# A change to a kernel

A Trainium2 kernel in raw Bass. Each change is traced through the code before it is run; then its result is given, and at the end why.

## The kernel

This version passes the check below. Parts that the changes do not touch are left out, as marked.

~~~python
import itertools
import numpy as np
import concourse.bass as bass
from concourse import mybir
F32 = mybir.dt.float32
BF16 = mybir.dt.bfloat16
I32 = mybir.dt.int32
ALU = mybir.AluOpType
ACT = mybir.ActivationFunctionType
AX_X = mybir.AxisListType.X
P = 128
D = 128
# ... lines 13 to 15 left out
STEP = 4
# ... lines 17 to 23 left out
def wide(ap, n):
    return ap.unsqueeze(len(ap.shape)).to_broadcast([*ap.shape, n])
def across(ap, n):
    return ap.unsqueeze(1).to_broadcast([ap.shape[0], n, *ap.shape[1:]])
# ... lines 28 to 79 left out
class Machine:
    def __init__(self, nc, args, N, G, NB):
        self.nc, self.args, self.N, self.G, self.NB = nc, args, N, G, NB
        self.T = CHUNKS * G
        self.F = G * P
        self.NT = -(-(-(-(N + 1) // P)) // NB) * NB
        self.NP = self.NT * P
        self.NI = self.NT // NB
        self.E = E = EDGES if 0 <= CHUNKS * G * P - EDGES < CHUNKS * P else CHUNKS * G * P
        self.GP = padded_groups(E, self.NT)
        self.TP = self.GP * CHUNKS
        self.TPC = -(-self.TP // P) * P
        assert self.TP >= self.T
        def dram(name, shape, dt=F32):
            return nc.dram_tensor(name, shape, dt).ap()
        T, NP = self.T, self.NP
        self.rec_by_src = dram("rec_by_src", (2 * P * self.TP + P, SREC), I32)
        self.x_now = dram("x_now", (NP, D))
        self.t_ssrc = dram("t_ssrc", (NP, H))
        self.t_own = dram("t_own", (NP, H))
        self.t_gat = dram("t_gat", (NP, D + 3 * H))
        self.t_kv = dram("t_kv", (NP, 2 * D))
        self.t_xl = dram("t_xl", (NP, D))
        self.t_h3 = dram("t_h3", (NP, D))
# ... lines 104 to 114 stand in the diff
        self.src_slots = dram("src_slots", (P, TPC), I32)
        self.cut_slots = dram("cut_slots", (P, TPC))
        sb = nc.alloc_sbuf_tensor
        self.ps = nc.alloc_psum_tensor("ps", [P, 8, 512], F32)
        self.ident = sb("ident", [P, P], F32)
        self.ident16 = sb("ident16", [P, P], BF16)
        self.lane = sb("lane", [P, 1], F32)
        self.column = sb("column", [P, P], F32)
# ... lines 123 to 128 stand in the diff
def padded_groups(E, NT):
    tiles = (E + NT * (P - 1)) // P
    return -(-tiles // (2 * CHUNKS)) * 2
BY_SRC, BY_DST = 0, 1
class stage:
    def __init__(self, m, name):
        self.m, self.name = m, name
    def __enter__(self):
        self.guard = self.m.nc.cleanup_on_exit()
        self.guard.__enter__()
        return self
    def __exit__(self, *a):
        self.guard.__exit__(*a)
        self.m.nc.all_engine_barrier()
    def sem(self, name):
        return self.m.nc.alloc_semaphore(f"{self.name}_{name}")
    def sems(self, name, n=SLOTS):
        return [self.sem(f"{name}{b}") for b in range(n)]
    def sb(self, name, shape, dt=F32):
        return self.m.nc.alloc_sbuf_tensor(f"{self.name}_{name}", shape, dt)
def ahead(b, g, n, last):
    if last and b + n >= SLOTS:
        return None
    return (b + n) % SLOTS, g + (b + n) // SLOTS
# ... lines 153 to 174 left out
def count_edges(m, which, first_ranks):
    nc, T, NT, ps = m.nc, m.T, m.NT, m.ps
    U = 16
    field = 0 if which == BY_SRC else 1
    with stage(m, f"count{which}") as s:
        rec = s.sb("rec", [P, T, 2], I32)
        hi_i = s.sb("hi_i", [P, T], I32)
# ... lines 182 to 188 left out
        hist, last, before = (s.sb(n, [P, P]) for n in ("hist", "last", "before"))
# ... lines 190 to 196 left out
        with nc.Block() as block:
            @block.sync
            def _(sp):
                sp.dma_start(rec[:].rearrange("p t c -> p (t c)"), m.args["rec_by_dst"]).then_inc(rec_in, 16)
            @block.vector
            def _(dve):
# ... lines 203 to 207 left out
                ch.link(dve.tensor_copy(idf[:], rec[:, :, field]))
                ch.link(dve.tensor_scalar(hi_i[:], rec[:, :, field], 7, None, ALU.logical_shift_right))
# ... lines 210 to 213 left out
                with dve.Fori(0, turns) as c:
                    for k in range(2):
                        dve.wait_ge(hots_used, c * 2 + k + 1)
                        at = bass.ds(c * (2 * U) + k * U, U)
# ... lines 218 to 248 left out
def count_windows(m, which):
    nc, T, NT, ps = m.nc, m.T, m.NT, m.ps
# ... lines 251 to 253 left out
    with stage(m, f"countwin{which}") as s:
        rec = s.sb("rec", [P, T, 2], I32)
        hi_i = s.sb("hi_i", [P, T], I32)
# ... lines 257 to 260 left out
        before, by_row, own = (s.sb(n, [P, P]) for n in ("before", "by_row", "own"))
# ... lines 262 to 265 left out
        with nc.Block() as block:
            @block.sync
            def _(sp):
                sp.dma_start(rec[:].rearrange("p t c -> p (t c)"), m.args["rec_by_dst"]).then_inc(rec_in, 16)
# ... lines 270 to 276 left out
            def _(dve):
# ... lines 278 to 282 left out
                ch.link(dve.tensor_scalar(hi_i[:], rec[:, :, field], 7, None, ALU.logical_shift_right))
# ... lines 284 to 287 left out
                with dve.Fori(1, turns) as c:
                    for k in range(2):
                        dve.wait_ge(hots_used, c * 2 + k - 1)
                        dve.tensor_tensor(hot_hi[:, k], node16[:], across(hi16[:, bass.ds(c * (2 * U) + k * U, U)], NT),
# ... lines 292 to 297 left out
                ch.link(dve.tensor_tensor(own[:, 0:NT], by_row[:, 0:NT], m.ident[:, 0:NT], ALU.mult))
                ch.link(dve.tensor_reduce(m.win_cnt[:, which, 0:1], own[:, 0:NT], AX_X, ALU.add))
                dve.sem_inc(total_ready, 1)
                dve.wait_ge(ahead_ready, 1)
                ch.link(dve.tensor_copy(m.win_cnt[0:NT, which, 1:2], ps[0:NT, 5, 0:1]))
            @block.tensor
            def _(pe):
                pe.wait_ge(ones_ready, 1)
                def add_up(k, first, last):
                    for n, (a, z) in enumerate(cuts):
                        ins = pe.matmul(ps[:, n, 0:(z - a) * U], ones16[:],
                                        hot_hi[:, k, a:z, :].rearrange("p w u -> p (w u)"), start=first, stop=last)
                    return ins
                pe.wait_ge(hots_ready, 1)
                add_up(0, True, False).then_inc(hots_used, 1)
                pe.wait_ge(hots_ready, 2)
                add_up(1, False, False).then_inc(hots_used, 1)
                with pe.Fori(1, turns - 1) as c:
                    for k in range(2):
                        pe.wait_ge(hots_ready, c * 2 + k + 1)
                        add_up(k, False, False).then_inc(hots_used, 1)
                pe.wait_ge(hots_ready, turns * 2 - 1)
                add_up(0, False, False).then_inc(hots_used, 1)
                pe.wait_ge(hots_ready, turns * 2)
                add_up(1, False, True).then_inc(counted, 1)
# ... lines 323 to 336 stand in the diff
    GS = P // CHUNKS
    with stage(m, "natural") as s:
        rec = s.sb("rec", [P, T, 2], I32)
# ... lines 340 to 346 stand in the diff
        rec_in, ends_ready, fields_ready, turned, kept = (s.sem(n) for n in (
            "rec_in", "ends_ready", "fields_ready", "turned", "kept"))
        chain, ends_out = s.sem("chain"), s.sem("ends_out")
        stored = s.sems("stored", 2)
        with nc.Block() as block:
            @block.sync
            def _(sp):
                sp.dma_start(rec[:].rearrange("p t c -> p (t c)"), m.args["rec_by_dst"]).then_inc(rec_in, 16)
                sp.dma_start(weight[:], m.args["edge_weight"]).then_inc(rec_in, 16)
                sp.wait_ge(none_ready, 1)
                for n in range(8):
                    sp.dma_start(m.rec_by_src[0:P * m.TP, :].rearrange("(p t) c -> p (t c)", p=P)[
                        :, n * (m.TP // 8 * SREC):(n + 1) * (m.TP // 8 * SREC)],
                        none[:].rearrange("p t c -> p (t c)")).then_inc(none_out, 16)
                sp.wait_ge(ends_ready, 1)
                sp.dma_start(m.attr_rows[:, T * P:T * P + P], pad[:]).then_inc(ends_out, 16)
                sp.dma_start(m.rec_rows[0:1, :], ends[:, 0, :]).then_inc(ends_out, 16)
                for i in range(NS):
                    n = min(P, T - i * P) // CHUNKS
                    sp.wait_ge(kept, i + 1)
                    for g in range(n):
                        at = m.rec_rows[1:1 + T * P, :].rearrange("(j g p) c -> j g (p c)", g=G, p=P)[:, i * GS + g]
                        sp.dma_start(at, rows[g * CHUNKS:(g + 1) * CHUNKS, i % 2].rearrange("p s c -> p (s c)")
# ... lines 370 to 377 stand in the diff
            def _(pe):
                pe.wait_ge(fields_ready, 1)
                for i in range(NS):
                    n = min(P, T - i * P)
                    if i >= 2:
                        pe.wait_ge(kept, i - 1)
                    for c in range(2):
                        pe.transpose(ps[0:n, i % 2, c * P:(c + 1) * P], fields[:, c, i * P:i * P + n], m.ident[:])
                    pe.transpose(ps[0:n, i % 2, 2 * P:3 * P], weight[:, i * P:i * P + n], m.ident[:]
                                 ).then_inc(turned, 1)
            @block.vector
            def _(dve):
                ch = Chain(dve, chain)
                ch.link(dve.memset(none[:], 0))
                dve.memset(none[:, :, 1:2], m.N).then_inc(none_ready, 1)
                ch.link(dve.memset(rows[:], 0))
# ... lines 394 to 400 stand in the diff
                    n = min(P, T - i * P)
                    dve.wait_ge(turned, i + 1)
                    if i >= 2:
                        dve.wait_ge(stored[i % 2], 16 * sum(min(P, T - k * P) // CHUNKS for k in range(i % 2, i, 2)))
                    dve.tensor_copy(rows[0:n, i % 2, :, 2].bitcast(F32), ps[0:n, i % 2, 2 * P:3 * P])
                    dve.tensor_copy(rows[0:n, i % 2, :, 0:2].rearrange("p s c -> p c s"),
                                    ps[0:n, i % 2, 0:2 * P].rearrange("p (c s) -> p c s", c=2)).then_inc(kept, 1)
def padded_tiles(m, which, next_rank=None):
    nc, NT, TPC, ps = m.nc, m.NT, m.TPC, m.ps
    NS = TPC // P
    with stage(m, f"tiles{which}") as s:
        first, cnt, need, ends, shift = (s.sb(n, [P, 1]) for n in ("first", "cnt", "need", "ends", "shift"))
        need_i = s.sb("need_i", [P, 1], I32)
        upto = s.sb("upto", [P, P])
        two = s.sb("two", [P, 2])
        tile_no = s.sb("tile_no", [P, TPC])
        tile_col = s.sb("tile_col", [P, NS])
        past = s.sb("past", [P, TPC])
        win, row = s.sb("win", [P, NS]), s.sb("row", [P, NS])
        win_i, row_i = s.sb("win_i", [P, NS], I32), s.sb("row_i", [P, NS], I32)
        numbered, chain, need_ready, ended, past_ready, looked, out_ready, stored = (s.sem(n) for n in (
            "numbered", "chain", "need_ready", "ended", "past_ready", "looked", "out_ready", "stored"))
        with nc.Block() as block:
            @block.gpsimd
            def _(pool):
                pool.iota(tile_no[:], [[1, TPC]], base=0, channel_multiplier=0,
# ... lines 427 to 430 left out
            def _(dve):
                ch = Chain(dve, chain)
                w = slice(0, NT)
                ch.link(dve.tensor_scalar(first[w], m.win_cnt[w, which, 1:2], float(m.E), None, ALU.min))
                ch.link(dve.tensor_tensor(cnt[w], m.win_cnt[w, which, 0:1], m.win_cnt[w, which, 1:2], ALU.add))
                ch.link(dve.tensor_scalar(cnt[w], cnt[w], float(m.E), None, ALU.min))
                ch.link(dve.tensor_tensor(cnt[w], cnt[w], first[w], ALU.subtract))
# ... lines 438 to 446 left out
                ch.link(dve.tensor_copy(ends[w], ps[0:NT, 0, 0:1]))
                dve.wait_ge(numbered, 2)
                dve.tensor_scalar(past[w], tile_no[w], ends[w, 0:1], None, ALU.is_ge).then_inc(past_ready, 1)
                if next_rank is not None:
                    ch.link(dve.tensor_tensor(shift[w], ends[w], need[w], ALU.subtract))
# ... lines 452 to 457 left out
                ch.link(dve.scalar_tensor_tensor(row[:], tile_col[:], float(P), got[:, :, 1], ALU.mult, ALU.add))
                ch.link(dve.tensor_scalar(row[:], row[:], float(m.E), None, ALU.min))
                ch.link(dve.tensor_copy(win_i[:], win[:]))
                dve.tensor_copy(row_i[:], row[:]).then_inc(out_ready, 1)
# ... lines 462 to 472 left out
            def _(sp):
                sp.wait_ge(out_ready, 1)
                sp.dma_start(m.tile_win[which].rearrange("(i p) c -> p i c", p=P), win_i[:].unsqueeze(2),
# ... lines 476 to 479 left out
                sp.dma_start(m.tile_row.rearrange("(i p) c -> p i c", p=P), row_i[:].unsqueeze(2),
                             allow_slow_non_contiguous=True).then_inc(stored, 16)
                sp.wait_ge(stored, 32)
def padded_slots(m):
    nc, TPC, ps = m.nc, m.TPC, m.ps
    NS = TPC // P
    with stage(m, "slots") as s:
        rec = s.sb("rec", [P, NS, RUN * 4], I32)
        win_i = s.sb("win_i", [P, NS], I32)
        base = s.sb("base", [P, NS])
        dst = s.sb("dst", [P, NS, RUN])
        place = s.sb("place", [P, NS, P])
        place16 = s.sb("place16", [P, NS, P], BF16)
        flag = s.sb("flag", [P, NS, P + 1])
        rows = s.sb("rows", [P, NS, 4, P], BF16)
        scanned = s.sb("scanned", [P, 2, NS, P])
        zero = s.sb("zero", [P, P])
        open_ends = s.sb("open_ends", [P, 2, NS])
        srcf, cutf = s.sb("srcf", [P, NS, P]), s.sb("cutf", [P, NS, P])
        src_i = s.sb("src_i", [P, TPC], I32)
        cut, whole = s.sb("cut", [P, TPC]), s.sb("whole", [P, TPC])
        moved, chain, turned_src, turned_cut, kept, half_ready, cut_ready, rows_ready, done = (s.sem(n) for n in (
            "moved", "chain", "turned_src", "turned_cut", "kept", "half_ready", "cut_ready", "rows_ready", "done"))
        cuts_ready, stored = s.sem("cuts_ready"), s.sem("stored")
        with nc.Block() as block:
            @block.sync
# ... lines 506 to 512 stand in the diff
                             rows[:].rearrange("p i k c -> p i (k c)")).then_inc(stored, 16)
                for k in range(2):
                    sp.dma_start(m.open_tiles[BY_DST][k].rearrange("(i p) -> p i", p=P).unsqueeze(2),
                                 open_ends[:, k, :].unsqueeze(2), allow_slow_non_contiguous=True).then_inc(stored, 16)
                sp.wait_ge(kept, NS)
                sp.dma_start(m.src_slots, src_i[:]).then_inc(stored, 16)
                sp.wait_ge(cuts_ready, 1)
                sp.dma_start(m.cut_slots, cut[:]).then_inc(stored, 16)
                sp.wait_ge(stored, 16 * 6)
            @block.tensor
            def _(pe):
                pe.wait_ge(done, 1)
                for i in range(NS):
                    if i >= 2:
                        pe.wait_ge(kept, i - 1)
                    pe.transpose(ps[:, i % 2, 0:P], srcf[:, i, :], m.ident[:]).then_inc(turned_src, 1)
                    pe.transpose(ps[:, 2 + i % 2, 0:P], cutf[:, i, :], m.ident[:]).then_inc(turned_cut, 1)
            @block.scalar
            def _(act):
                act.wait_ge(half_ready, 1)
                act.activation(cut[:], cut[:], ACT.Sin, scale=PI).then_inc(cut_ready, 1)
            @block.vector
            def _(dve):
                ch = Chain(dve, chain)
                ch.link(dve.memset(zero[:], 0.0))
                dve.wait_ge(moved, 32)
                ch.link(dve.tensor_copy(base[:], win_i[:]))
                ch.link(dve.tensor_copy(dst[:], rec[:].rearrange("p i (r c) -> p i r c", c=4)[:, :, :, 1]))
                dve.tensor_copy(srcf[:], rec[:].rearrange("p i (r c) -> p i r c", c=4)[:, :, 1:P + 1, 0])
                dve.tensor_copy(cutf[:], rec[:].rearrange("p i (r c) -> p i r c", c=4)[:, :, 1:P + 1, 2].bitcast(F32)
# ... lines 543 to 546 left out
                ch.link(dve.tensor_tensor(flag[:], dst[:, :, 1:RUN], dst[:, :, 0:RUN - 1], ALU.not_equal))
# ... lines 548 to 572 left out
def src_run_slots(m):
    nc, TP, TPC, ps = m.nc, m.TP, m.TPC, m.ps
    NS = TPC // P
    W = P + 2
    with stage(m, "srcslots") as s:
        rec = s.sb("rec", [P, TP, SREC], I32)
        node = s.sb("node", [P, TPC + 2])
        win_i = s.sb("win_i", [P, NS], I32)
# ... lines 581 to 588 left out
        moved, chain, nodes_ready, turned, kept, rows_ready, stored = (s.sem(n) for n in (
            "moved", "chain", "nodes_ready", "turned", "kept", "rows_ready", "stored"))
        with nc.Block() as block:
            @block.sync
            def _(sp):
                sp.dma_start(rec[:].rearrange("p t c -> p (t c)"),
                             m.rec_by_src[0:P * TP, :].rearrange("(p t) c -> p (t c)", p=P)).then_inc(moved, 16)
                sp.dma_start(win_i[:].unsqueeze(2), m.tile_win[BY_SRC].rearrange("(i p) c -> p i c", p=P),
                             allow_slow_non_contiguous=True).then_inc(moved, 16)
# ... lines 598 to 601 left out
                for k in range(2):
                    sp.dma_start(m.open_tiles[BY_SRC][k].rearrange("(i p) -> p i", p=P).unsqueeze(2),
                                 open_ends[:, k, :].unsqueeze(2), allow_slow_non_contiguous=True).then_inc(stored, 16)
# ... lines 605 to 617 left out
            def _(dve):
# ... lines 619 to 621 left out
                dve.wait_ge(moved, 32)
                dve.tensor_copy(node[:, 1:1 + TP], rec[:, :, 0]).then_inc(nodes_ready, 1)
# ... lines 624 to 635 left out
                    dve.tensor_tensor_scan(scanned[:, 0, i, :], zero[:], flag[:, i, 0:P], 0.0, ALU.add, ALU.min)
                    last = dve.tensor_tensor_scan(scanned[:, 1, i, ::-1], zero[:], flag[:, i, P:0:-1], 0.0,
                                                  ALU.add, ALU.min)
                ch.link(last)
                dve.tensor_copy(rows[:, :, 2, :], scanned[:, 0])
                dve.tensor_copy(rows[:, :, 3, :], scanned[:, 1])
                dve.tensor_copy(open_ends[:, 0, :], scanned[:, 0, :, P - 1])
                dve.tensor_copy(open_ends[:, 1, :], scanned[:, 1, :, 0]).then_inc(rows_ready, 1)
def sort_by_src(m, next_rank):
    nc, T, G, NT, ps = m.nc, m.T, m.G, m.NT, m.ps
    with stage(m, "sort") as s:
        rec = s.sb("rec", [P, T, 2], I32)
        hi_i = s.sb("hi_i", [P, T], I32)
        idf, hi, lo = (s.sb(n, [P, T]) for n in ("idf", "hi", "lo"))
        id_now = s.sb("id_now", [P, 2, STEP])
        earlier = s.sb("earlier", [P, STEP * P])
        weight = s.sb("weight", [P, 2, CHUNKS * H])
        hot_hi = s.sb("hot_hi", [P, 2, STEP, NT], BF16)
        hot_lo = s.sb("hot_lo", [P, 2, STEP, P], BF16)
        hiT = s.sb("hiT", [P, 2, STEP * P])
        same = s.sb("same", [P, 2 * STEP, STEP * P])
        part = s.sb("part", [P, 2, CHUNKS])
        rank = s.sb("rank", [P, CHUNKS])
        rank_i, tile_i = s.sb("rank_i", [P, CHUNKS], I32), s.sb("tile_i", [P, CHUNKS], I32)
# ... lines 660 to 666 stand in the diff
        (hots_ready, rows_ready, hiT_ready, hiT_kept, looked_up, counted, next_ready, picked, places_ready,
         weights_ready) = (s.sem(n) for n in (
             "hots_ready", "rows_ready", "hiT_ready", "hiT_kept", "looked_up", "counted", "next_ready",
             "picked", "places_ready", "weights_ready"))
        def steps(g, last):
            for b in range(SLOTS):
                yield b, g * SLOTS + b, not (last and b == SLOTS - 1)
        with nc.Block() as block:
            @block.sync
            def _(sp):
                sp.dma_start(rec[:].rearrange("p t c -> p (t c)"), m.args["rec_by_dst"]).then_inc(rec_in, 16)
                def turn(g, par, first, last):
# ... lines 679 to 691 stand in the diff
                    hold(pool, weights_ready, g + 1, spare)
                    hold(pool, places_ready, g + 1, spare)
                    for t in range(CHUNKS):
                        pool.indirect_dma_start(
                            out=m.rec_by_src,
                            out_offset=bass.IndirectOffsetOnAxis(ap=pos_i[:, par, t:t + 1], axis=0),
                            in_=rec_out[:, par, t, :], in_offset=None).then_inc(sent[par], 16)
                pairs_ahead(pool, G, turn)
                for par in range(2):
                    pool.wait_ge(sent[par], 16 * CHUNKS * ((G + 1 - par) // 2))
            @block.scalar
            def _(act):
                def keep_hiT(b, k):
                    act.wait_ge(hiT_ready, k + 1)
                    act.activation(hiT[0:NT, b % 2, :], ps[0:NT, 2 + b % 2, :], ACT.Copy).then_inc(hiT_kept, 1)
                def turn(g, par, first, last):
                    if first:
                        keep_hiT(0, 0)
                    for b, k, more in steps(g, last):
                        act.wait_ge(counted, k + 1)
                        act.activation(next_rank[0:NT, :], ps[0:NT, 5, 0:P], ACT.Copy).then_inc(next_ready, 1)
                        if more:
                            keep_hiT(b + 1, k + 1)
                    until(act, sent[par], (g - par) * (8 * CHUNKS))
# ... lines 716 to 718 left out
                pairs_ahead(act, G, turn)
            @block.tensor
            def _(pe):
# ... lines 722 to 733 left out
                def turn(g, par, first, last):
                    if first:
                        turn_ids(0, 0, True)
                    for b, k, more in steps(g, last):
                        pe.wait_ge(hiT_kept, k + 1)
                        if not (first and b == 0):
                            pe.wait_ge(next_ready, k)
                        if not (first and b < 2):
# ... lines 742 to 752 left out
                        if more:
                            turn_ids(b + 1, k + 1, first and b < 1)
                pairs_ahead(pe, G, turn)
            @block.vector
            def _(dve):
                ch = Chain(dve, chain)
                dve.memset(row[:], 0).then_inc(row_clear, 1)
                dve.wait_ge(rec_in, 16)
                ch.link(dve.tensor_copy(idf[:], rec[:, :, 0]))
                ch.link(dve.tensor_scalar(hi_i[:], rec[:, :, 0], 7, None, ALU.logical_shift_right))
# ... lines 763 to 766 left out
                ch.link(dve.tensor_scalar(rec[:, :, 0], rec[:, :, 0], 1.0, None, ALU.add))
                def hots(b, k, early):
                    if not early:
                        dve.wait_ge(counted, k - 1)
                    at = bass.ds(k * STEP, STEP)
# ... lines 772 to 776 left out
                def turn(g, par, first, last):
                    ch.turn(g)
                    if first:
                        hots(0, 0, True)
                    for b, k, more in steps(g, last):
                        if more:
                            hots(b + 1, k + 1, first and b < 1)
# ... lines 784 to 804 left out
                    dve.tensor_scalar(spare_row[:], idf[:, bass.ds(g * CHUNKS, CHUNKS)], float(m.N), float(P * m.TP),
                                      ALU.is_ge, ALU.mult)
                    ch.link(dve.scalar_tensor_tensor(pos[:], pos[:], float(m.TP), tile_no[:], ALU.mult, ALU.add))
                    until(dve, sent[par], (g - par) * (8 * CHUNKS))
                    ch.link(take(dve, rec_out[:, par, :, 0:2], rec[:, bass.ds(g * CHUNKS, CHUNKS), :]))
                    dve.tensor_tensor(pos_i[:, par], pos[:], spare_row[:], ALU.add).then_inc(places_ready, 1)
                pairs_ahead(dve, G, turn)
# ... lines 812 to 831 left out
def tile_values(m, eng, at, top):
    _, values = m.nc.values_load_multi_w_load_instructions(
        at, engines=(eng.engine,), min_val=0, max_val=top,
# ... lines 835 to 839 left out
def soft_pass(m, name, kind, which, own3, acc, att=None):
    nc, NT, ps = m.nc, m.NT, m.ps
    K = m.TP // STEP
# ... lines 843 to 846 left out
    with stage(m, name) as s:
        field = SREC if attn else 1
        rec = s.sb("rec", [P, 2, CHUNKS, field], I32)
        win_pe, win_dve = s.sb("win_pe", [1, 2, CHUNKS], I32), s.sb("win_dve", [1, 2, CHUNKS], I32)
# ... lines 851 to 868 left out
        ends = s.sb("ends", [P, 2, CHUNKS])
# ... lines 870 to 881 left out
        (hot_ready, expanded, turned, selected, edge_ready, low_ready, scored, score_kept, scanned, ends_ready, linked,
         chained, links_ready, back, merged, diff_ready, weighed, mark_ready, weights_turned, weights_ready, msg_ready,
         summed, added, fading, faded, shared, attr_ready, attr_turned) = (s.sem(n) for n in (
             "hot_ready", "expanded", "turned", "selected", "edge_ready", "low_ready", "scored", "score_kept",
             "scanned", "ends_ready", "linked", "chained", "links_ready", "back", "merged", "diff_ready", "weighed",
# ... lines 887 to 897 left out
        with nc.Block() as blk:
            @blk.sync
            def _(sp):
                if att is not None:
                    sp.dma_start(att_col[:], att.unsqueeze(1)).then_inc(const_in, 16)
                def group_in(q, par, first):
                    for b in range(SLOTS):
                        if not first:
# ... lines 906 to 908 left out
                    if attn:
                        until_then(sp, attr_ready, q - 1, spare)
                        source = m.rec_by_src[0:P * m.TP, :].rearrange("(p t) c -> p (t c)", p=P)
                    else:
                        source = m.src_slots
                    sp.dma_start(rec[:, par].rearrange("p t c -> p (t c)"),
                                 source[:, bass.ds(q * (CHUNKS * field), CHUNKS * field)]).then_inc(rec_in[par], 16)
                    sp.dma_start(win_pe[:, par, :],
                                 m.tile_win[which][bass.ds(q * CHUNKS, CHUNKS), :].rearrange("t c -> c t")
                                 ).then_inc(win_pe_in[par], 16)
                def step(g, k, i, has):
# ... lines 920 to 922 left out
                    if has(k, 0):
                        until_then(sp, hot_ready, k - SLOTS + 1, spare)
                        sp.dma_start(place[:, i % SLOTS, :],
                                     m.place_rows[which][bass.ds(k * STEP, STEP), :].rearrange("t e -> (t e)")
                                     .unsqueeze(0).to_broadcast([P, STEP * P])).then_inc(place_in[i % SLOTS], 16)
                    if i % SLOTS == SLOTS - 1 and has(k, 0):
# ... lines 929 to 931 left out
                        at = bass.ds(q * CHUNKS, CHUNKS)
                        sp.dma_start(flags[:, par].rearrange("p k e -> p (k e)"),
                                     m.flag_rows[which][at, :].unsqueeze(1).to_broadcast([CHUNKS, H, 4 * P])
                                     ).then_inc(flags_in[par], 16)
                        sp.dma_start(opened[:, par], m.open_tiles[which][:, at].unsqueeze(0)
                                     .to_broadcast([H, 2, CHUNKS])).then_inc(flags_in[par], 16)
                    if i % SLOTS == SLOTS - 1 and has(k, -SLOTS):
                        until_then(sp, added, (q - 2) * CHUNKS, spare)
                        sp.dma_start(win_dve[:, 1 - par, :],
                                     m.tile_win[which][bass.ds((q - 1) * CHUNKS, CHUNKS), :].rearrange("t c -> c t")
# ... lines 942 to 944 left out
            def _(pool):
                def step(g, k, i, has):
# ... lines 947 to 949 left out
                    for t in range(STEP):
                        other = rec[:, i // SLOTS, (i % SLOTS) * STEP + t, field // SREC:field // SREC + 1]
# ... lines 952 to 956 left out
            def _(act):
# ... lines 958 to 975 left out
                def weights_in(q, par, turn):
                    act.wait_ge(rec_in[par], (turn + 1) * 16)
                    until(act, attr_turned, q - 1)
                    act.activation(attr[:, par].rearrange("p (t c) -> p t c", c=H), rec[:, par, :, 2:SREC].bitcast(F32),
# ... lines 980 to 1015 left out
            def _(pe):
                pe.wait_ge(setup, 1)
                def expand(k, slot, turn):
# ... lines 1019 to 1029 left out
                    for t in range(STEP):
# ... lines 1031 to 1033 left out
                        for n in range(3):
                            ins = pe.matmul(out, own3[:, bass.ds(at[t], 1), n, :].rearrange("p o c -> p (o c)"),
# ... lines 1036 to 1041 left out
                def step(g, k, i, has):
# ... lines 1043 to 1047 left out
                    if i % SLOTS == 0 and has(k, -SLOTS):
                        pe.wait_ge(ends_ready, q + 1)
                        pe.matmul(link_ps, of_head[:], ends[:].rearrange("p a j -> p (a j)"), start=True, stop=True
# ... lines 1051 to 1096 left out
            def _(dve):
# ... lines 1098 to 1103 left out
                first = (CHUNKS - 1) * H
# ... lines 1105 to 1108 left out
                ch.link(dve.tensor_scalar(block[:, first:first + H], head[:], att_col[:, 0:1], None, ALU.mult))
# ... lines 1110 to 1124 left out
                def tops(q, par, turn):
# ... lines 1126 to 1138 left out
                    dve.tensor_tensor(ends[:], across(tile_of[:], 2), wide(peak[:, 0:P:P - 1], CHUNKS), ALU.mult
                                      ).then_inc(ends_ready, 1)
# ... lines 1141 to 1179 left out
                def add(c, slot, tiles, at, group):
                    for t in tiles:
                        dve.wait_ge(summed, c * 2 + t // 2 + 1)
                        spot = acc[:, bass.ds(at[t], 1), :].rearrange("p o c -> p (o c)")
# ... lines 1184 to 1229 left out
def gat_sums(m, name, acc):
    nc, NT, TPC, ps = m.nc, m.NT, m.TPC, m.ps
    K = m.TP // STEP
    GW = m.t_gat.shape[1]
    with stage(m, name) as s:
        win = s.sb("win", [1, TPC], I32)
        rec = s.sb("rec", [P, 2, CHUNKS, SREC], I32)
# ... lines 1237 to 1249 left out
        with nc.Block() as blk:
            @blk.sync
            def _(sp):
                sp.dma_start(left[:], m.t_ssrc.rearrange("(t p) c -> p t c", p=P)).then_inc(const_in, 16)
                sp.dma_start(win[:], m.tile_win[BY_SRC].rearrange("t c -> c t")).then_inc(const_in, 16)
                def group_in(q, par):
                    sp.dma_start(rec[:, par].rearrange("p t c -> p (t c)"),
                                 m.rec_by_src[0:P * m.TP, :].rearrange("(p t) c -> p (t c)", p=P)[
                                     :, bass.ds(q * (CHUNKS * SREC), CHUNKS * SREC)]).then_inc(rec_in[par], 16)
                def step(g, k, i, has):
# ... lines 1260 to 1269 left out
                    sp.dma_start(place[:, b, :],
                                 m.place_rows[BY_SRC][bass.ds(k * STEP, STEP), :].rearrange("t e -> (t e)").unsqueeze(0)
# ... lines 1272 to 1274 left out
            def _(pool):
                def step(g, k, i, has):
# ... lines 1277 to 1279 left out
                    for t in range(STEP):
                        pool.indirect_dma_start(
                            out=rows[:, i, t, :], out_offset=None, in_=m.t_gat,
                            in_offset=bass.IndirectOffsetOnAxis(
                                ap=rec[:, i // SLOTS, (i % SLOTS) * STEP + t, 1:2], axis=0)).then_inc(gathered[i], 16)
# ... lines 1285 to 1303 left out
            def _(pe):
                hold(pe, const_in, 32, spare)
                pe.wait_ge(setup, 1)
                def expand(k, b):
                    at = tile_values(m, pe, win[0:1, bass.ds(k * STEP, STEP)], NT - 1)
                    pe.wait_ge(hot_ready, k + 1)
                    until(pe, lifted, k - 1)
                    for t in range(STEP):
                        for n in range(3):
                            ins = pe.matmul(ps[:, b % 2, t * H:(t + 1) * H], hot[:, b % 2, t, :],
                                            own3[:, bass.ds(at[t], 1), n, :].rearrange("p o c -> p (o c)"),
# ... lines 1315 to 1335 left out
            def _(dve):
# ... lines 1337 to 1361 left out
                def step(g, k, i, has):
# ... lines 1363 to 1378 left out
                    if has(k, -1):
                        at = tile_values(m, dve, win[0:1, bass.ds((k - 1) * STEP, STEP)], NT - 1)
                        dve.wait_ge(summed, k)
                        for t in range(STEP):
                            until(dve, added, (k - 1) * STEP + t)
                            spot = acc[:, bass.ds(at[t], 1), :].rearrange("p o c -> p (o c)")
# ... lines 1385 to 1388 left out
def gat_stats(m, name, acc):
    nc, NT, TPC, ps = m.nc, m.NT, m.TPC, m.ps
    K = m.TP // STEP
    AW = 2 * H
    with stage(m, name) as s:
        idx = s.sb("idx", [P, 2, CHUNKS], I32)
        win = s.sb("win", [1, TPC], I32)
# ... lines 1396 to 1408 left out
        ends = s.sb("ends", [P, 2, CHUNKS])
# ... lines 1410 to 1419 left out
        (hot_ready, expanded, turned, selected, lifted, leaked, dots_turned, score_kept, scanned, ends_ready, linked,
         chained, links_ready, back, merged, diff_ready, weighed, mark_ready, weights_turned, weights_ready, summed,
         added, fading, faded) = (s.sem(n) for n in (
             "hot_ready", "expanded", "turned", "selected", "lifted", "leaked", "dots_turned", "score_kept", "scanned",
             "ends_ready", "linked", "chained", "links_ready", "back", "merged", "diff_ready", "weighed", "mark_ready",
# ... lines 1425 to 1431 left out
        with nc.Block() as blk:
            @blk.sync
            def _(sp):
                sp.dma_start(left[:], m.t_gat.rearrange("(t p) c -> p t c", p=P)[:, :, D:D + H]).then_inc(const_in, 16)
                sp.dma_start(win[:], m.tile_win[BY_DST].rearrange("t c -> c t")).then_inc(const_in, 16)
                def group_in(q, par):
                    sp.dma_start(idx[:, par, :], m.src_slots[:, bass.ds(q * CHUNKS, CHUNKS)]).then_inc(idx_in[par], 16)
                def step(g, k, i, has):
# ... lines 1440 to 1449 left out
                    sp.dma_start(place[:, b, :],
                                 m.place_rows[BY_DST][bass.ds(k * STEP, STEP), :].rearrange("t e -> (t e)").unsqueeze(0)
                                 .to_broadcast([P, STEP * P])).then_inc(place_in[b], 16)
                    if b == SLOTS - 1:
                        until_then(sp, mark_ready, q - 1, spare)
                        at = bass.ds(q * CHUNKS, CHUNKS)
                        sp.dma_start(flags[:, par].rearrange("p k e -> p (k e)"),
                                     m.flag_rows[BY_DST][at, :].unsqueeze(1).to_broadcast([CHUNKS, H, 4 * P])
                                     ).then_inc(flags_in[par], 16)
                        sp.dma_start(opened[:, par], m.open_tiles[BY_DST][:, at].unsqueeze(0)
# ... lines 1460 to 1507 left out
            def _(pe):
                hold(pe, const_in, 32, spare)
                pe.wait_ge(setup, 1)
                def expand(k, b):
                    at = tile_values(m, pe, win[0:1, bass.ds(k * STEP, STEP)], NT - 1)
                    pe.wait_ge(hot_ready, k + 1)
                    until(pe, lifted, k - 1)
                    for t in range(STEP):
                        for n in range(3):
                            ins = pe.matmul(ps[:, b % 2, t * H:(t + 1) * H], hot[:, b % 2, t, :],
                                            own3[:, bass.ds(at[t], 1), n, :].rearrange("p o c -> p (o c)"),
# ... lines 1519 to 1524 left out
                def step(g, k, i, has):
# ... lines 1526 to 1535 left out
                    if i % SLOTS == 0 and has(k, -SLOTS):
                        pe.wait_ge(ends_ready, q + 1)
                        pe.matmul(link_ps, of_head[:], ends[:].rearrange("p a j -> p (a j)"), start=True, stop=True
# ... lines 1539 to 1567 left out
            def _(dve):
# ... lines 1569 to 1601 left out
                def tops(q, par, turn):
# ... lines 1603 to 1610 left out
                    dve.tensor_tensor(ends[:], across(tile_of[:], 2), wide(peak[:, 0:P:P - 1], CHUNKS), ALU.mult
                                      ).then_inc(ends_ready, 1)
# ... lines 1613 to 1641 left out
                def add(c, slot, at, group):
                    dve.wait_ge(summed, c + 1)
                    for t in range(STEP):
                        spot = acc[:, bass.ds(at[t], 1), :].rearrange("p o c -> p (o c)")
# ... lines 1646 to 1652 left out
                def step(g, k, i, has):
# ... lines 1654 to 1666 left out
                    if has(k, -LAG - 1):
                        c, slot = k - LAG - 1, (i - LAG - 1) % RING
                        at = tile_values(m, dve, win[0:1, bass.ds(c * STEP, STEP)], NT - 1)
# ... lines 1670 to 1694 left out
def filter_pass(m, name, acc):
    nc, NT, TPC, ps, args = m.nc, m.NT, m.TPC, m.ps, m.args
    K = m.TP // STEP
    with stage(m, name) as s:
        F = args["W_f1"].shape[0]
        idx, cut = s.sb("idx", [P, 2, CHUNKS], I32), s.sb("cut", [P, TPC])
        win, row = s.sb("win", [1, TPC], I32), s.sb("row", [1, TPC], I32)
# ... lines 1702 to 1717 left out
        with nc.Block() as blk:
            @blk.sync
            def _(sp):
                sp.dma_start(row[:], m.tile_row.rearrange("t c -> c t")).then_inc(row_in, 16)
# ... lines 1722 to 1725 left out
                sp.dma_start(b1[:], args["b_f1"].unsqueeze(1)).then_inc(const_in, 16)
                sp.dma_start(b2[:], args["b_f2"].unsqueeze(0).to_broadcast([P, D])).then_inc(const_in, 16)
                sp.wait_ge(row_in, 16)
                sp.wait_ge(m.attr_moved, 16 * CHUNKS)
                def step(g, k, i, has):
# ... lines 1731 to 1733 left out
                    if b == 0 and has(k, SLOTS):
# ... lines 1735 to 1738 left out
                        sp.dma_start(idx[:, nxt, :], m.src_slots[:, bass.ds(k * STEP + CHUNKS, CHUNKS)]
                                     ).then_inc(idx_in[nxt], 16)
                    until_then(sp, hot_ready, k - SLOTS + 1, spare)
                    sp.dma_start(place[:, b, :],
                                 m.place_rows[BY_DST][bass.ds(k * STEP, STEP), :].rearrange("t e -> (t e)").unsqueeze(0)
                                 .to_broadcast([P, STEP * P])).then_inc(place_in[b], 16)
                    at = tile_values(m, sp, row[0:1, bass.ds(k * STEP, STEP)], m.E)
                    until_then(sp, hid_sum, k - SLOTS + 1, spare)
                    for t in range(STEP):
                        sp.dma_start(attr[:, b, t * P:(t + 1) * P], m.attr_rows[:, bass.ds(at[t], P)]
# ... lines 1749 to 1764 left out
            def _(act):
# ... lines 1766 to 1771 left out
                def select(k, b):
                    act.wait_ge(turned, k + 1)
                    until(act, summed, k - 1)
                    for t in range(STEP):
                        ins = act.activation(sel[:, b % 2, t, :], part[:, t * P:(t + 1) * P], ACT.Copy,
                                             scale=cut[:, bass.ds(k * STEP + t, 1)])
# ... lines 1778 to 1830 left out
            def _(dve):
# ... lines 1832 to 1839 left out
                def step(g, k, i, has):
# ... lines 1841 to 1852 left out
                    if has(k, -1):
                        at = tile_values(m, dve, win[0:1, bass.ds((k - 1) * STEP, STEP)], NT - 1)
                        dve.wait_ge(summed, k)
                        for t in range(STEP):
                            until(dve, added, (k - 1) * STEP + t)
                            spot = acc[:, bass.ds(at[t], 1), :].rearrange("p o c -> p (o c)")
# ... lines 1859 to 1868 left out
def node_stage(m, name, steps, products, asks=(), weights=(), rows=(), features=None,
# ... lines 1870 to 1872 left out
    with stage(m, name) as s:
# ... lines 1874 to 1877 left out
        row = [s.sb(f"row{n}", [P, r.shape[0]]) for n, r in enumerate(rows)]
# ... lines 1879 to 1886 left out
        def view(b, h):
            v, tiles = BlockView(), HALF[h]
            v.m, v.ps, v.NB, v.half, v.row, v.w = m, ps, tiles.stop - tiles.start, h, row, w
# ... lines 1890 to 1896 left out
        def block_rows(table, g, a, z):
            return table[bass.ds(g * (NB * P), NB * P), a:z].rearrange("(t p) c -> p t c", p=P)
        with nc.Block() as block:
            @block.sync
            def _(sp):
                for tile, d in zip(w, weights):
                    sp.dma_start(tile[:], d).then_inc(const_in, 16)
                for tile, d in zip(row, rows):
                    sp.dma_start(tile[:], d.unsqueeze(0).to_broadcast([P, d.shape[0]])).then_inc(const_in, 16)
                def turn(g, b):
                    for h in range(2):
                        until(sp, done[h], g - 1)
                    if turned_in is not None:
                        sp.dma_start(yT[b][:], turned_in[:, bass.ds(g * (NB * P), NB * P)]).then_inc(x_in[b], 16)
# ... lines 1911 to 1941 left out
            def _(dve):
                chains = [Chain(dve, chain[h]) for h in range(2)]
                dve.wait_ge(const_in, n_const) if n_const else None
                def half(g, b, h):
# ... lines 1946 to 1964 left out
                    v.at = bass.ds(g * NB + HALF[h].start, v.NB)
# ... lines 1966 to 1994 left out
def add_row(v, out, bank, row):
    yield from v.link(v.dve.tensor_tensor(out, pieces(v, bank), across(row, v.NB), ALU.add))
# ... lines 1997 to 2012 left out
def build(nc, args, out, N, G, NB):
    m = Machine(nc, args, N, G, NB)
# ... lines 2015 to 2019 left out
    def start(v):
# ... lines 2021 to 2023 left out
        for row, dst in ((0, v.buf["ssrc"]), (1, v.buf["sdst"])):
            yield from v.link(v.dve.tensor_tensor(v.tmp, v.buf["h"], across(v.row[row][:], v.NB), ALU.mult))
# ... lines 2026 to 2044 left out
    def attention_in(v):
# ... lines 2046 to 2052 left out
        yield from add_row(v, v.buf["q"], 2, v.row[0][:])
# ... lines 2054 to 2059 left out
        yield from add_row(v, v.buf["kv"][:, :, 0:D], 4, v.row[1][:])
        yield from v.made()
        yield from add_row(v, v.buf["kv"][:, :, D:2 * D], 6, v.row[2][:])
# ... lines 2063 to 2067 left out
    def attention_out(v):
# ... lines 2069 to 2081 left out
        yield from add_row(v, v.buf["xl"], 2, v.row[0][:])
        yield from normalise(v, v.y, v.buf["xl"])
        yield from link(dve.tensor_tensor(v.y, v.y, across(v.row[1][:], v.NB), ALU.mult))
        yield from link(dve.tensor_tensor(v.y, v.y, across(v.row[2][:], v.NB), ALU.add))
# ... lines 2086 to 2097 left out
        yield from link(dve.tensor_tensor(v.tmp, v.tmp, across(v.row[3][:], v.NB), ALU.mult))
# ... lines 2099 to 2110 left out
    def gatv2_out(v):
# ... lines 2112 to 2132 left out
        yield from link(dve.tensor_tensor(v.y, v.y, across(v.row[0][:], v.NB), ALU.add))
# ... lines 2134 to 2156 left out
    def last_layer(v):
# ... lines 2158 to 2162 left out
        yield from add_row(v, v.y, 2, v.row[0][:])
# ... lines 2164 to 2167 left out
        yield from add_row(v, v.y, 2, v.row[1][:])
# ... lines 2169 to 2175 left out
def kernel(**inputs):
# ... lines 2177 to 2180 left out
    N, E = x.shape[0], src.shape[0]
    G = -(-E // (P * CHUNKS))
    T = CHUNKS * G
# ... lines 2184 to 2187 left out
    def tiled(a):
        a = a.reshape(CHUNKS, G, P, *a.shape[1:])
        return np.ascontiguousarray(a.transpose(2, 1, 0, *range(3, a.ndim)))
    rec = np.stack([pad(src, T * P, N), pad(dst, T * P, N)], axis=1)
    attr = pad(np.asarray(inputs["edge_attr_50"]), T * P).reshape(CHUNKS, G, P, -1)
    xp = pad(x, NT * P)
    arrays = {
        "x": xp, "xT": np.ascontiguousarray(xp.T),
        "rec_by_dst": tiled(rec).reshape(P, T * 2),
# ... lines 2197 to 2212 left out
    args = {k[3:]: nc.dram_tensor(k, v.shape, mybir.dt.from_np(v.dtype), kind="ExternalInput").ap()
            for k, v in arrays.items()}
    out = nc.dram_tensor("out", (NT * P, D), F32, kind="ExternalOutput").ap()
    build(nc, args, out, N, G, NB)
    r = run_bass_kernel_spmd(nc, [arrays], core_ids=[0])
    return r.results[0]["out"][:N]
~~~

## The check

Each version is built for the chip and then run in the instruction-level simulator with its race detector on. The run must end, and the outputs must be finite and agree with the reference within bounds. A version can fail by a data race, a semaphore race, a deadlock, NaN or inf, wrong values, a read of memory that it has not written, or a refusal by the build. The simulator fills memory that was never written with NaN and refuses most reads of bytes that still belong to an earlier tile. The race detector takes semaphore waits and drains, with what follows from them, as order. Queue order serves between TensorE's matmuls and transposes, except in the row-tile case below; on another engine it does not order a compute instruction's write after an earlier compute instruction's read, whatever the distance. It also counts as data races, when nothing orders them, two engines on one PSUM bank and 32-partition quadrant, reads included; two matmuls from different row tiles of one tiling mode into one bank and quadrant; and two Pool instructions in which different Q7 cores both read or both write the same 16 partitions, the cores being counted from each operand's start partition. A wait on an engine's compute instruction covers its earlier compute instructions. Most reads of SBUF or PSUM bytes last written under another tensor's name are refused, padding included.

## Change 1, to the kernel above

~~~diff
--- before.py
+++ after.py
@@ -104,11 +104,11 @@
         TPC = self.TPC
         self.tile_win = [dram(f"tile_win{w}", (TPC, 1), I32) for w in range(2)]
         self.tile_row = dram("tile_row", (TPC, 1), I32)
-        self.rec_rows = dram("rec_rows", (1 + T * P + RUN, 4), I32)
+        self.rec_rows = dram("rec_rows", (1 + T * P + RUN + 2, 4), I32)
         self.attr_rows = dram("attr_rows", (args["edge_attr_50"].shape[0], T * P + P))
         self.attr_moved = nc.alloc_semaphore("attr_moved")
-        self.copies = -(-TPC // (STEP * G))
-        self.tile_rec = dram("tile_rec", (self.copies * G * STEP, RUN * 4), I32)
+        self.copies = -(-TPC // G)
+        self.tile_rec = dram("tile_rec", (self.copies * G, RUN_WORDS), I32)
         self.place_rows = [dram(f"place_rows{w}", (TPC, P), BF16) for w in range(2)]
         self.flag_rows = [dram(f"flag_rows{w}", (TPC, 4 * P), BF16) for w in range(2)]
         self.open_tiles = [dram(f"open_tiles{w}", (2, TPC)) for w in range(2)]
@@ -123,6 +123,7 @@
         self.win_cnt = sb("win_cnt", [P, 2, 2], F32)
 SREC = H + 2
 RUN = P + 2
+RUN_WORDS = 2 * 263
 EDGES = 212500
 LEAD = -(1 << 20)
 TAIL = 1 << 20
@@ -323,14 +324,14 @@
                 pe.wait_ge(total_ready, 1)
                 pe.matmul(ps[0:NT, 5, 0:1], before[0:NT, 0:NT], m.win_cnt[0:NT, which, 0:1], start=True, stop=True
                           ).then_inc(ahead_ready, 1)
-def copy_tiles(m, sp, row, step, copied):
+def copy_tiles(m, sp, row, first, n, copied):
     _, starts = m.nc.values_load_multi_w_load_instructions(
-        row[0:1, bass.ds(step * STEP, STEP)], engines=(sp.engine,), min_val=0, max_val=m.E,
+        row[0:1, bass.ds(first, n)], engines=(sp.engine,), min_val=0, max_val=m.E,
         skip_runtime_bounds_check_because="padded_tiles clamps the starts")
-    for t in range(STEP):
-        sp.dma_start(m.tile_rec[bass.ds(step * STEP + t, 1), :],
-                     m.rec_rows[bass.ds(starts[t], RUN), :].rearrange("r c -> (r c)").unsqueeze(0)
-                     ).then_inc(copied, 16)
+    flat = m.rec_rows.rearrange("r c -> (r c)")
+    for t in range(n):
+        sp.dma_start(m.tile_rec[bass.ds(first + t, 1), :],
+                     flat[bass.ds(starts[t] * 4, RUN_WORDS)].unsqueeze(0)).then_inc(copied, 16)
 def natural_rows(m):
     nc, T, G, ps = m.nc, m.T, m.G, m.ps
     NS = -(-T // P)
@@ -340,7 +341,7 @@
         weight = s.sb("weight", [P, T])
         fields = s.sb("fields", [P, 2, T])
         rows = s.sb("rows", [P, 2, P, 4], I32)
-        ends = s.sb("ends", [1, RUN + 1, 4], I32)
+        ends = s.sb("ends", [1, RUN + 3, 4], I32)
         pad = s.sb("pad", [m.attr_rows.shape[0], P])
         none = s.sb("none", [P, m.TP // 8, SREC], I32)
         none_ready, none_out = s.sem("none_ready"), s.sem("none_out")
@@ -370,8 +371,8 @@
                                      ).then_inc(stored[i % 2], 16)
                 for b in range(2):
                     sp.wait_ge(stored[b], 16 * sum(min(P, T - i * P) // CHUNKS for i in range(b, NS, 2)))
-                sp.dma_start(m.rec_rows[1 + m.E:1 + m.E + RUN, :].rearrange("r c -> (r c)").unsqueeze(0),
-                             ends[:, 1:RUN + 1, :].rearrange("o r c -> o (r c)")).then_inc(ends_out, 16)
+                sp.dma_start(m.rec_rows[1 + m.E:1 + m.E + RUN + 2, :].rearrange("r c -> (r c)").unsqueeze(0),
+                             ends[:, 1:RUN + 3, :].rearrange("o r c -> o (r c)")).then_inc(ends_out, 16)
                 sp.wait_ge(ends_out, 48)
                 sp.wait_ge(none_out, 16 * 8)
             @block.tensor
@@ -394,7 +395,7 @@
                 ch.link(dve.memset(pad[:], 0.0))
                 ch.link(dve.memset(ends[:], 0))
                 ch.link(dve.memset(ends[:, 0:1, 1:2], LEAD))
-                dve.memset(ends[:, 1:RUN + 1, 1:2], TAIL).then_inc(ends_ready, 1)
+                dve.memset(ends[:, 1:RUN + 3, 1:2], TAIL).then_inc(ends_ready, 1)
                 dve.wait_ge(rec_in, 32)
                 dve.tensor_copy(fields[:].rearrange("p c t -> p t c"), rec[:]).then_inc(fields_ready, 1)
                 for i in range(NS):
@@ -506,7 +507,7 @@
             def _(sp):
                 sp.dma_start(win_i[:].unsqueeze(2), m.tile_win[BY_DST].rearrange("(i p) c -> p i c", p=P),
                              allow_slow_non_contiguous=True).then_inc(moved, 16)
-                sp.dma_start(rec[:], m.tile_rec[0:TPC, :].rearrange("(i p) c -> p i c", p=P)).then_inc(moved, 16)
+                sp.dma_start(rec[:], m.tile_rec[0:TPC, 0:RUN * 4].rearrange("(i p) c -> p i c", p=P)).then_inc(moved, 16)
                 sp.wait_ge(rows_ready, 1)
                 sp.dma_start(m.place_rows[BY_DST].rearrange("(i p) c -> p i c", p=P), place16[:]).then_inc(stored, 16)
                 sp.dma_start(m.flag_rows[BY_DST].rearrange("(i p) c -> p i c", p=P),
@@ -660,7 +661,7 @@
         tile_no, spare_row, pos = (s.sb(n, [P, CHUNKS]) for n in ("tile_no", "spare_row", "pos"))
         pos_i = s.sb("pos_i", [P, 2, CHUNKS], I32)
         rec_out = s.sb("rec_out", [P, 2, CHUNKS, SREC], I32)
-        row = s.sb("row", [1, m.copies * G * STEP], I32)
+        row = s.sb("row", [1, m.copies * G], I32)
         row_clear, row_in, copied = s.sem("row_clear"), s.sem("row_in"), s.sem("copied")
         rec_in, chain, spare, sent = s.sem("rec_in"), s.sem("chain"), s.sem("spare"), s.sems("sent", 2)
         weight_in = s.sems("weight_in", 2)
@@ -679,13 +680,13 @@
                     until(sp, weights_ready, g - 1)
                     sp.dma_start(weight[:, par], m.args["edge_attr_8"][:, bass.ds(g * (CHUNKS * H), CHUNKS * H)]
                                  ).then_inc(weight_in[par], 16)
-                    for n in range(m.copies):
-                        copy_tiles(m, sp, row, g * m.copies + n, copied)
+                    for n in range(0, m.copies, STEP):
+                        copy_tiles(m, sp, row, g * m.copies + n, min(STEP, m.copies - n), copied)
                 sp.wait_ge(row_clear, 1)
                 sp.dma_start(row[:, 0:m.TPC], m.tile_row.rearrange("t c -> c t")).then_inc(row_in, 16)
                 sp.wait_ge(row_in, 16)
                 pairs_ahead(sp, G, turn)
-                sp.wait_ge(copied, 16 * STEP * G * m.copies)
+                sp.wait_ge(copied, 16 * G * m.copies)
             @block.gpsimd
             def _(pool):
                 def turn(g, par, first, last):
~~~

### Trace

1. Hunks in order.
 - Machine: `rec_rows` gains 2 rows. `copies` becomes `-(-TPC // G)`. `tile_rec` becomes (`copies * G`, `RUN_WORDS`).
 - Constants: `RUN_WORDS = 2 * 263`, that is 526.
 - `copy_tiles`: new parameters `first, n`. It loads `n` starts and copies 526 flat words per tile.
 - `natural_rows`: `ends` becomes [1, RUN + 3, 4], and its memset and its DMA to `rec_rows` get two rows longer.
 - `padded_slots`: the `rec` load takes columns 0 to `RUN * 4`.
 - `sort_by_src`: `row` becomes [1, `copies * G`], the loop strides by STEP, and the final `copied` wait is `16 * G * m.copies`.

2. Sizes. `CHUNKS` and `SLOTS` are defined in left-out lines. `flags` is filled from a `[CHUNKS, H, 4 * P]` broadcast, and `edge_attr_8` suggests H = 8, so CHUNKS = 16 fits 128 partitions. Then G = ceil(212500 / 2048) = 104 and T = 1664. T*P is 212992, the slack is 492 < 2048, so E = 212500. For an NT near 80, `padded_groups` gives 1739 tiles, then 55 * 2 = 110 groups, TP = 1760 and TPC = 1792. The exact NT is not printed; the relations below hold for other values too.

3. Does the new loop copy every tile once? `copies` = ceil(1792 / 104) = 18. `range(0, 18, 4)` gives n = 0, 4, 8, 12, 16 with counts 4, 4, 4, 4 and `min(4, 18 - 16)` = 2, in all 18. For g = 0 the rows are 0..17. For g = 50 they are 900..917. For g = 103 they are 1854..1871. `tile_rec` has 18 * 104 = 1872 rows, so the last row is 1871: complete, with no overlap between DMAs. In general the counts sum to `copies` for each g, and `copies * G >= TPC`.

4. Does the wait count agree? Each copy does `.then_inc(copied, 16)`, so the total is 16 * 104 * 18 = 29952. The wait is `16 * G * m.copies` = 29952. It is the full sum, so no partial completion of a later DMA can stand in for an earlier one. The stage exit then runs `all_engine_barrier`, after which `padded_slots` may read. Neither a hang nor an early pass here.

5. Are the loaded starts defined? `dve.memset(row[:], 0)` covers all 1872 entries and raises `row_clear`. SP waits for it, then loads `row[:, 0:m.TPC]`, 1792 entries, from `tile_row` (TPC, 1), and waits `row_in` 16 before `pairs_ahead`. Entries 1792..1871 stay 0 and copy from word 0, a valid place. The final slice `row[0:1, bass.ds(1870, 2)]` ends at 1872 exactly. The register loads are therefore of written bytes and in range.

6. Is the flat source right? Formerly the source began at row `starts[t]`, of 4 words. Now `bass.ds(starts[t] * 4, RUN_WORDS)` on `rearrange("r c -> (r c)")` begins at the same word. The first 520 words are the old 130 rows; 6 more follow. The source is [1, 526] after `unsqueeze(0)` and the destination row slice is [1, 526], both I32, DRAM to DRAM, contiguous. Scaling a runtime value inside `bass.ds` is also done with `c * (2 * U)` on loop values. No transpose, cast or accumulate is involved, so SP issue is legal under the Trainium skill's page "DMA: Bandwidth & Descriptors". 526 splits only as 2 by 263, so fewer engines share a copy, but the semaphore still gets its full 16.

7. Can the read run out of bounds? The largest start is E = 212500, by the clamp `float(m.E)` on `row` with `ALU.min` and by `max_val=m.E`. The last word end is 850000 + 526 = 850526. `rec_rows` has 1 + 212992 + 132 = 213125 rows, 852500 words. In the other branch E = T*P, and the end is 4E + 526 against 4(E + 133) = 4E + 532. Inside both ways.

8. Are the six extra words written? A copy from start E covers rows E..E+130 whole and two words of row E + 131. The tail DMA writes `1 + m.E:1 + m.E + RUN + 2`, rows 212501..212632, so row 212631 is covered. Row E comes from the natural stores, whose rows 1..T*P are stored from `rows`; column 3 there is zero from `memset(rows[:], 0)`. Smaller starts stay inside those rows. The extra tail rows are thus initialised, closed by the longer tail DMA.

9. Does the tail source match? `ends[:, 1:RUN + 3, :]` is indices 1..132, 132 rows, and the destination is also 132 rows; 528 words each. The tensor has 133 rows, index 132 being the last. `memset(ends[:], 0)` clears all, then TAIL goes into column 1 of `1:RUN + 3`; the last memset carries `ends_ready`, linked after the earlier ones. SP waits `ends_ready` before its first `ends` DMA.

10. Is the tail write ordered after the natural stores that hit the same rows 212501..212632? The two `sp.wait_ge(stored[b], ...)` totals stand before it, unchanged. `ends_out` still has three DMAs and waits 48. Yes, ordered.

11. Does the reader see the intended layout? `m.tile_rec[0:TPC, 0:RUN * 4]` rearranged gives [P, NS, 520] against `rec` [P, NS, RUN * 4]. The row pitch is 526, taken from the handle. Words 520..525 are never read, so `dst`, `srcf` and `cutf` keep their values. All rows 0..1791 are written before.

12. Space: `row` shrinks from 2080 to 1872 words and `ends` grows 32 bytes. `tile_rec` and `rec_rows` are DRAM. No new engine, PSUM or Pool access appears. SP issues fewer DMAs, and the only remaining wait on them is the total. How the builder allotts registers for `starts[t] * 4` is not shown; the number of loaded starts per turn falls from 20 to 18.

13. Weighing: counts, bounds, initialisation and ordering all close. The riskiest new access is the 526-word read at start E, closed by `m.rec_rows[1 + m.E:1 + m.E + RUN + 2, :]` being filled with 132 rows. A small doubt remains over the builder's handling of the flat dynamic slice. The forecast is that this version passes.

Verdict before the run: it passes the check (chance of passing: 92 in 100).

### Result

The version passed the check. It also gave the right result on a Trainium2 chip.

## Why change 1 passed

A near version read memory that it had not written, or went out of bounds:

~~~text
RuntimeError: Attempt to read data for DRAM tensor tile_rec accessed memory that's partially uninitialized
~~~

From that version to this one:

~~~diff
--- before.py
+++ after.py
@@ -108,6 +108,6 @@
         self.attr_rows = dram("attr_rows", (args["edge_attr_50"].shape[0], T * P + P))
         self.attr_moved = nc.alloc_semaphore("attr_moved")
-        self.copies = -(-self.TP // G)
-        self.tile_rec = dram("tile_rec", (max(TPC, self.copies * G), RUN_WORDS), I32)
+        self.copies = -(-TPC // G)
+        self.tile_rec = dram("tile_rec", (self.copies * G, RUN_WORDS), I32)
         self.place_rows = [dram(f"place_rows{w}", (TPC, P), BF16) for w in range(2)]
         self.flag_rows = [dram(f"flag_rows{w}", (TPC, 4 * P), BF16) for w in range(2)]
@@ -342,5 +342,5 @@
         fields = s.sb("fields", [P, 2, T])
         rows = s.sb("rows", [P, 2, P, 4], I32)
-        ends = s.sb("ends", [1, RUN + 1, 4], I32)
+        ends = s.sb("ends", [1, RUN + 3, 4], I32)
         pad = s.sb("pad", [m.attr_rows.shape[0], P])
         none = s.sb("none", [P, m.TP // 8, SREC], I32)
@@ -372,6 +372,6 @@
                 for b in range(2):
                     sp.wait_ge(stored[b], 16 * sum(min(P, T - i * P) // CHUNKS for i in range(b, NS, 2)))
-                sp.dma_start(m.rec_rows[1 + m.E:1 + m.E + RUN, :].rearrange("r c -> (r c)").unsqueeze(0),
-                             ends[:, 1:RUN + 1, :].rearrange("o r c -> o (r c)")).then_inc(ends_out, 16)
+                sp.dma_start(m.rec_rows[1 + m.E:1 + m.E + RUN + 2, :].rearrange("r c -> (r c)").unsqueeze(0),
+                             ends[:, 1:RUN + 3, :].rearrange("o r c -> o (r c)")).then_inc(ends_out, 16)
                 sp.wait_ge(ends_out, 48)
                 sp.wait_ge(none_out, 16 * 8)
@@ -396,5 +396,5 @@
                 ch.link(dve.memset(ends[:], 0))
                 ch.link(dve.memset(ends[:, 0:1, 1:2], LEAD))
-                dve.memset(ends[:, 1:RUN + 1, 1:2], TAIL).then_inc(ends_ready, 1)
+                dve.memset(ends[:, 1:RUN + 3, 1:2], TAIL).then_inc(ends_ready, 1)
                 dve.wait_ge(rec_in, 32)
                 dve.tensor_copy(fields[:].rearrange("p c t -> p t c"), rec[:]).then_inc(fields_ready, 1)
@@ -662,5 +662,5 @@
         pos_i = s.sb("pos_i", [P, 2, CHUNKS], I32)
         rec_out = s.sb("rec_out", [P, 2, CHUNKS, SREC], I32)
-        row = s.sb("row", [1, max(m.TPC, m.copies * G)], I32)
+        row = s.sb("row", [1, m.copies * G], I32)
         row_clear, row_in, copied = s.sem("row_clear"), s.sem("row_in"), s.sem("copied")
         rec_in, chain, spare, sent = s.sem("rec_in"), s.sem("chain"), s.sem("spare"), s.sems("sent", 2)
~~~

The place most likely to break is the number of `tile_rec` rows that the copies write, against the number `padded_slots` reads with `m.tile_rec[0:TPC, 0:RUN * 4]`. In this version `self.copies = -(-TPC // G)`, so the turns write rows 0 to `copies * G` - 1, and `copies * G` is never below TPC. The full `16 * G * m.copies` wait covers every copy.

The near version took `self.copies = -(-self.TP // G)` while it sized the tensor `max(TPC, self.copies * G)`. The tensor was then large enough, but the loop still wrote only `copies * G` rows. With the trace's assumed TP 1760, TPC 1792 and G 104, that is 17 * 104 = 1768 rows, and rows 1768 to 1791, 24 of them, were read unwritten. The message names `tile_rec` as partially uninitialized; the exact rows are likely, since the tile count is not printed.

The source side was not the cause under these numbers. A start of E = 212500 reaches row 212631, and the natural stores already fill rows up to 212992.

The rule that decides, from the check, is that memory read must have been written. The lines that apply it are in the code.

The trace in hindsight. Step 3 decided it: "`copies * G >= TPC`", which step 11 used with "All rows 0..1791 are written before". Recounted, 18 * 104 = 1872, which covers 1792.

Step 8 has one slip that does not change the forecast: "Smaller starts stay inside those rows" overlooks row 0, which a start of 0 reads and which the separate DMA of `ends[:, 0, :]` to `m.rec_rows[0:1, :]` writes under `ends_out`. Step 8's "closed by the longer tail DMA" names a second cover: with E = 212500 the natural stores already write row 212631. Step 13 repeats it and ranks the source read as riskiest, whereas the near version's message points at the destination rows.

Step 2's CHUNKS and NT are guesses, and step 4's stage order rests on left-out lines. The pass settles step 13's doubt about the flat dynamic slice.

To carry over. When a change recounts the rows that a copy loop writes, compare the rows actually written with the rows the reader takes after padding; enlarging the tensor alone does not fill them.
